# A change to a kernel

A Trainium2 kernel in Tile for eight cores. Each change is traced through the code before it is run; then its result is given, and at the end why.

## The inputs

From the reference program:

~~~python
kernel_name = 'mk_xattn_ffn_d1_seqx_r4_16de3d'
~~~

The reference program's inputs, by name, type and shape, before any split over the cores:

~~~text
x: bfloat16 [4, 512, 512]
ctx_2048: bfloat16 [4, 1024, 512]
mask_1xSxS2_ff0: bfloat16 [1, 512, 1024]
L0_xattn_Wq: bfloat16 [512, 2048]
L0_xattn_bq: bfloat16 [2048]
L0_xattn_Wk: bfloat16 [512, 512]
L0_xattn_bk: bfloat16 [512]
L0_xattn_Wv: bfloat16 [512, 512]
L0_xattn_bv: bfloat16 [512]
L0_xattn_Wo: bfloat16 [2048, 512]
L0_xattn_qn_w: bfloat16 [128]
L0_xattn_kn_w: bfloat16 [128]
L0_ffn_w_gate: bfloat16 [2048, 512]
L0_ffn_w_up: bfloat16 [2048, 512]
L0_ffn_w_down: bfloat16 [512, 2048]
~~~

## The kernel

This version passes the check below.

~~~python
import math
from contextlib import ExitStack
import concourse.bass as bass
import concourse.tile as tile
from concourse import mybir
from concourse.libnrt import (
    PhysicalAddress,
    get_dma_mask_from_physical,
    logical_to_physical_core_id,
)
from concourse.masks import make_identity
F32 = mybir.dt.float32
BF16 = mybir.dt.bfloat16
I32 = mybir.dt.int32
I16 = mybir.dt.int16
ALU = mybir.AluOpType
ACT = mybir.ActivationFunctionType
AX = mybir.AxisListType
ENG = mybir.EngineType
GROUPS = [list(range(8))]
MAGIC = 12582912.0
BMAGIC = 192.0
FFN_ELEMS = 2048 * 512
W_LIMIT = 4.0
M_LIMIT = 20.0
VW = 130
VOFF = 2048
KVW = VOFF + 16 * VW
PARTS = [(0, 256), (256, 384), (384, 512)]
def input_shard_spec():
    ab = ("core_a", "core_b")
    all8 = ("core_a", "core_b", "hbm")
    return {
        "x": (ab, "hbm", None),
        "ctx_2048": (ab, "hbm", None),
        "mask_1xSxS2_ff0": (None, "hbm", None),
        "L0_ffn_w_gate": (all8, None),
        "L0_ffn_w_up": (all8, None),
        "L0_ffn_w_down": (None, all8),
    }
def kernel(tc: tile.TileContext, ins: dict, outs: list) -> None:
    nc = tc.nc
    x, ctx, mask = ins["x"], ins["ctx_2048"], ins["mask_1xSxS2_ff0"]
    Wq, Wk, Wv, Wo = (ins["L0_xattn_" + n] for n in ("Wq", "Wk", "Wv", "Wo"))
    bq, bk, bv = (ins["L0_xattn_" + n] for n in ("bq", "bk", "bv"))
    qn, kn = ins["L0_xattn_qn_w"], ins["L0_xattn_kn_w"]
    wg, wu, wd = (ins["L0_ffn_" + n] for n in ("w_gate", "w_up", "w_down"))
    out = outs[0]
    with ExitStack() as es:
        cp = es.enter_context(tc.tile_pool(name="const", bufs=1))
        wp = es.enter_context(tc.tile_pool(name="work", bufs=2))
        ps = es.enter_context(tc.tile_pool(name="ps", bufs=1, space=bass.MemoryType.PSUM))
        def ps_s():
            return ps.tile([128, 2, 512], F32, name="s", tag="s", bufs=2)
        def ps_o(shape=(128, 512), dt=F32):
            return ps.tile(list(shape), dt, name="o", tag="o", bufs=3)
        def ps_t(shape=(128, 8, 128), dt=BF16):
            return ps.tile(list(shape), dt, name="t", tag="t", bufs=1)
        def w2k(name):
            return wp.tile([128, 4, 256], BF16, name=name, tag="pe", bufs=4)
        def pm2k(name):
            return wp.tile([128, 4, 256], BF16, name=name, tag="pm", bufs=3)
        def f4k(shape, name):
            return wp.tile(list(shape), F32, name=name, tag="f4", bufs=4)
        def t1k(shape, name):
            return wp.tile(list(shape), BF16, name=name, tag="t1", bufs=4)
        es.enter_context(tc.manual_schedule(engines={ENG.PE, ENG.Activation, ENG.DVE, ENG.SP}))
        wk_s = cp.tile([128, 4, 512], BF16, name="wk_s")
        wv_s = cp.tile([128, 4, 512], BF16, name="wv_s")
        x_n = cp.tile([128, 2, 512], BF16, name="x_n")
        wq_s = cp.tile([128, 4, 2048], BF16, name="wq_s", tag="b16")
        m_n = cp.tile([128, 2, 2, 512], BF16, name="m_n", tag="m4")
        w_n = [cp.tile([128, 1024], BF16, name=f"w_n{i}") for i in range(3)]
        vec_n = cp.tile([26, 128], BF16, name="vec_n")
        def row(v):
            return v[:].rearrange("(h d) -> h d", d=128)
        ctxT = cp.tile([128, 4, 512], BF16, name="ctxT", tag="cT")
        em = cp.tile([128, 8, 256], BF16, name="em", tag="c4")
        xl = cp.tile([128, 2, 512], BF16, name="xl")
        xT = cp.tile([128, 2, 4, 128], BF16, name="xT")
        wk_v = Wk[:, :].rearrange("(c p) n -> p c n", p=128)
        nc.scalar.dma_start(out=wk_s[:, 0, :], in_=wk_v[:, 0, :])
        nc.scalar.dma_start(out=wk_s[:, 1, :], in_=wk_v[:, 1, :])
        nc.scalar.dma_start(out=wk_s[:, 2:4, :], in_=wk_v[:, 2:4, :])
        nc.scalar.dma_start(out=vec_n[24:25, :], in_=row(qn))
        nc.gpsimd.dma_start(out=vec_n[0:16, :], in_=row(bq))
        nc.gpsimd.dma_start(out=vec_n[20:24, :], in_=row(bv))
        nc.gpsimd.dma_start(out=vec_n[16:20, :], in_=row(bk))
        nc.gpsimd.dma_start(out=vec_n[25:26, :], in_=row(kn))
        nc.scalar.preload_act_table_set("natural_log_exp_and_others")
        for lo, hi in ((0, 1), (1, 4)):
            nc.sync.dma_start_transpose(out=ctxT[:, lo:hi, :], in_=ctx[0, :, lo * 128:hi * 128])
        nc.sync.dma_start(out=x_n[:], in_=x[0, :, :].rearrange("(t p) n -> p t n", p=128))
        nc.sync.dma_start(out=wv_s[:], in_=Wv[:, :].rearrange("(c p) n -> p c n", p=128))
        wq_v = Wq[:, :].rearrange("(c p) n -> p c n", p=128)
        def load_wq(g):
            nc.sync.dma_start(out=wq_s[:, :, g * 512:(g + 1) * 512], in_=wq_v[:, :, g * 512:(g + 1) * 512])
        load_wq(0)
        half = nc.sync.partition_id() % 2
        for b, lo in enumerate((half * 512, (1 - half) * 512)):
            nc.sync.dma_start_transpose(out=em[:, b * 4:(b + 1) * 4, :], in_=mask[0, :, bass.ds(lo, 512)])
        ident = cp.tile([128, 128], BF16, name="ident")
        make_identity(nc, ident[:])
        onesm = cp.tile([128, 128], BF16, name="onesm")
        nc.vector.memset(onesm[:], 1.0 / 128.0)
        onesf = cp.tile([128, 128], F32, name="onesf")
        nc.vector.memset(onesf[:], 1.0)
        neghalf = cp.tile([128, 1], F32, name="neghalf")
        nc.vector.memset(neghalf[:], -0.5)
        eps6 = cp.tile([128, 1], F32, name="eps6")
        nc.vector.memset(eps6[:], 1e-6)
        eps5 = cp.tile([128, 1], F32, name="eps5")
        nc.vector.memset(eps5[:], 1e-5)
        magic = cp.tile([128, 1], F32, name="magic")
        nc.vector.memset(magic[:], MAGIC)
        lnsc = cp.tile([128, 1], F32, name="lnsc")
        nc.vector.memset(lnsc[:], -0.5 * math.log(128.0))
        kv = [cp.tile([128, KVW], BF16, name=f"kv{i}") for i in range(2)]
        def kT(j):
            return kv[j][:, 0:2048].rearrange("p (g e) -> p g e", g=4)
        def vv(j):
            return kv[j][:, VOFF:KVW].rearrange("p (t g c) -> p t g c", t=4, g=4)
        nc.gpsimd.memset(vv(0)[:, :, :, 128:130], 1.0)
        warm = ps_t((128, 128), F32)
        def warm_up(n):
            for _ in range(n):
                nc.tensor.matmul(warm[:], lhsT=onesm[:], rhs=onesm[:], start=True, stop=True)
        warm_up(22)
        st = cp.tile([128, 2, 6], F32, name="st")
        mv = cp.tile([128, 2, 2], F32, name="mv")
        rs = cp.tile([128, 2], F32, name="rs")
        wqk = cp.tile([128, 1], F32, name="wqk")
        vec = cp.tile([128, 26], F32, name="vec")
        def x_stats(t):
            nc.vector.bn_stats(out=st[:, t, :], in_=x_n[:, t, :])
            nc.vector.bn_aggr(out=mv[:, t, :], in_=st[:, t, :])
        def x_rstd():
            nc.scalar.activation(out=rs[:], in_=mv[:, :, 1], func=ACT.Ln, bias=eps5[:], scale=1.0)
            nc.scalar.activation(out=rs[:], in_=rs[:], func=ACT.Exp, scale=-0.5)
        ksq = cp.tile([128, 4, 512], BF16, name="ksq", tag="b6")
        kps = {}
        def k_proj(c):
            for g in (2, 3, 0, 1):
                if c == 0:
                    kps[g] = ps_s()[:, 0, :] if g < 2 else ps_o()[:]
                nc.tensor.matmul(kps[g], lhsT=wk_s[:, c, g * 128:(g + 1) * 128], rhs=ctxT[:, c, :], start=(c == 0), stop=(c == 3))
        def k_square(g):
            nc.scalar.activation(out=ksq[:, g, :], in_=kps[g], func=ACT.Square, bias=vec[:, 16 + g:17 + g], scale=1.0)
        def k_store(g):
            nc.vector.tensor_scalar(out=kT(0)[:, g, :], in0=kps[g], scalar1=vec[:, 16 + g:17 + g], scalar2=wqk[:], op0=ALU.add, op1=ALU.mult)
        kr = cp.tile([128, 16], BF16, name="kr")
        def k_ssq():
            ss = ps_o((128, 16), F32)
            for j in range(16):
                nc.tensor.matmul(ss[:, j:j + 1], lhsT=ksq[:, j // 4, (j % 4) * 128:(j % 4 + 1) * 128], rhs=onesm[:, 0:1], start=True, stop=True)
            kl = wp.tile([128, 16], F32, name="kl", bufs=1)
            nc.scalar.activation(out=kl[:], in_=ss[:], func=ACT.Ln, bias=eps6[:], scale=1.0)
            nc.scalar.activation(out=kr[:], in_=kl[:], func=ACT.Exp, bias=lnsc[:], scale=-0.5)
        def k_mul(gp):
            bc = ps_s()
            for j in range(8):
                nc.tensor.matmul(bc[:, j // 4, (j % 4) * 128:(j % 4 + 1) * 128], lhsT=kr[:, gp * 8 + j:gp * 8 + j + 1].broadcast_to([128, 128]), rhs=ident[:], start=True, stop=True)
            kk = kv[0][:, gp * 1024:(gp + 1) * 1024]
            nc.vector.tensor_mul(out=kk, in0=bc[:].rearrange("p a b -> p (a b)"), in1=kk)
        def v_proj(t):
            s = ps_o()
            for c in range(4):
                nc.tensor.matmul(s[:], lhsT=ctxT[:, c, t * 128:(t + 1) * 128], rhs=wv_s[:, c, :], start=(c == 0), stop=(c == 3))
            sv = s[:].rearrange("p (g d) -> p g d", g=4)
            nc.scalar.copy(out=vv(0)[:, t, :, 0:128], in_=sv)
        def xl_norm(t):
            nc.vector.tensor_scalar(out=xl[:, t, :], in0=x_n[:, t, :], scalar1=mv[:, t, 0:1], scalar2=rs[:, t:t + 1], op0=ALU.subtract, op1=ALU.mult)
        wst = cp.tile([128, 3], F32, name="wst")
        wb = [cp.tile([128, 1024], BF16, name=f"wb{i}") for i in range(3)]
        def w_sum(i):
            nc.vector.tensor_reduce(out=wst[:, i:i + 1], in_=w_n[i][:], axis=AX.X, op=ALU.add, apply_absolute_value=True)
        def exp_mask(b):
            emb = em[:, :, b * 128:(b + 1) * 128]
            nc.scalar.activation(out=emb, in_=emb, func=ACT.Exp)
        for c in range(4):
            k_proj(c)
            if c == 1:
                vt = ps_t((128, 26))
                nc.tensor.transpose(vt[:], vec_n[:], ident[0:26, 0:26])
                nc.vector.tensor_copy(out=vec[:], in_=vt[:])
                nc.vector.tensor_mul(out=wqk[:], in0=vec[:, 24:25], in1=vec[:, 25:26])
        x_stats(0)
        x_stats(1)
        k_square(2)
        x_rstd()
        k_square(3)
        v_proj(0)
        k_square(0)
        k_square(1)
        k_store(2)
        xl_norm(0)
        xl_norm(1)
        k_store(3)
        k_store(0)
        v_proj(1)
        nc.sync.dma_start_transpose(out=xT[:].rearrange("p t c q -> p (t c) q"), in_=xl[:].rearrange("p t n -> p (t n)"))
        load_wq(1)
        nc.sync.dma_start_transpose(out=w_n[0][:].rearrange("p (c f) -> p c f", c=4), in_=wg[:, :])
        nc.sync.dma_start_transpose(out=w_n[1][:].rearrange("p (c f) -> p c f", c=4), in_=wu[:, :])
        load_wq(2)
        nc.sync.dma_start_transpose(out=w_n[2][:].rearrange("p (j d) -> p j d", j=2), in_=wd[:, :])
        load_wq(3)
        k_store(1)
        v_proj(2)
        k_ssq()
        v_proj(3)
        k_mul(0)
        k_mul(1)
        exp_mask(0)
        exp_mask(1)
        QT = cp.tile([128, 16, 256], BF16, name="QT", tag="b8a")
        qb01 = cp.tile([128, 2, 4, 256], BF16, name="qb01")
        qr = cp.tile([128, 4, 8], BF16, name="qr")
        qbs, sqs, late = {}, {}, []
        def q_half(g, jp):
            if jp == 0:
                if g == 2:
                    late.append(cp.tile([128, 2, 4, 256], BF16, name="qb23", tag="cT"))
                qbs[g] = late[0][:, g - 2, :, :] if g >= 2 else qb01[:, g, :, :]
            qb = qbs[g]
            q = ps_o((128, 2, 256))
            for j in range(2):
                h = g * 4 + jp * 2 + j
                for c in range(4):
                    nc.tensor.matmul(q[:, j, :], lhsT=wq_s[:, c, h * 128:(h + 1) * 128], rhs=xT[:, :, c, :], start=(c == 0), stop=(c == 3))
            for j in range(2):
                h = g * 4 + jp * 2 + j
                if (g, jp) in ((1, 1), (3, 0)):
                    nc.vector.tensor_scalar_add(out=qb[:, jp * 2 + j, :], in0=q[:, j, :], scalar1=vec[:, h:h + 1])
                else:
                    nc.scalar.activation(out=qb[:, jp * 2 + j, :], in_=q[:, j, :], func=ACT.Identity, bias=vec[:, h:h + 1], scale=1.0)
        def q_square(g):
            sq = w2k("sq")
            eng = nc.gpsimd if g >= 2 else nc.vector
            eng.tensor_mul(out=sq[:], in0=qbs[g], in1=qbs[g])
            sqs[g] = sq
        def q_proj(g):
            q_half(g, 0)
            q_half(g, 1)
            q_square(g)
        def q_ssq(g):
            sq = sqs.pop(g)
            ss = ps_t((128, 8), F32)
            for j in range(8):
                nc.tensor.matmul(ss[:, j:j + 1], lhsT=sq[:, j // 2, (j % 2) * 128:(j % 2 + 1) * 128], rhs=onesm[:, 0:1], start=True, stop=True)
            ql = wp.tile([128, 8], F32, name="ql", tag="nl", bufs=3)
            nc.scalar.activation(out=ql[:], in_=ss[:], func=ACT.Ln, bias=eps6[:], scale=1.0)
            nc.scalar.activation(out=qr[:, g, :], in_=ql[:], func=ACT.Exp, scale=-0.5)
        def q_mul(g, t):
            bc = ps_t((128, 4, 128), F32)
            for j in range(4):
                nc.tensor.matmul(bc[:, j, :], lhsT=qr[:, g, j * 2 + t:j * 2 + t + 1].broadcast_to([128, 128]), rhs=ident[:], start=True, stop=True)
            q = slice(t * 128, (t + 1) * 128)
            nc.vector.tensor_mul(out=QT[:, g * 4:g * 4 + 4, q], in0=bc[:], in1=qbs[g][:, :, q])
        w_sum(0)
        q_proj(0)
        with tc.collective(replica_groups=GROUPS, shared_outs=[kv[1][:]], sems=1, alternate_barrier_sems=True) as cc:
            for arm in tc.SwitchCoreId([ENG.Pool], n=128):
                me = arm.pa.phys
                other = me ^ 1
                pa = PhysicalAddress.from_phys(other)
                cc.remote_dma(kv[1][:], kv[0][:], remote_sem=cc.sems[0], pid=pa.pnc, routing_id=pa.rid, dma_engine_mask=get_dma_mask_from_physical(me, other))
            cc.wait_inc(cc.sems[0], 16, acquire=[kv[1][:]])
        mx = cp.tile([128, 2, 512], BF16, name="mx", tag="s2")
        rmx = cp.tile([128, 3], F32, name="rmx")
        bad = cp.tile([128, 3], BF16, name="bad")
        cnt = cp.tile([128, 1], F32, name="cnt")
        flag = cp.tile([128, 1], I32, name="flag")
        def bound_check():
            yield
            for t in range(2):
                nc.vector.tensor_scalar(out=mx[:].rearrange("p t e -> p (t e)"), in0=m_n[:, t, :, :].rearrange("p b e -> p (b e)"), scalar1=1.0, scalar2=-3.0e38, op0=ALU.mult, op1=ALU.max, accum_out=rmx[:, t:t + 1])
                yield
            nc.vector.tensor_copy(out=rmx[:, 2:3], in_=wqk[:])
            yield
            nc.vector.tensor_mul(out=rmx[:], in0=rmx[:], in1=rmx[:])
            yield
            nc.vector.tensor_scalar(out=bad[:, 0:2], in0=rmx[:, 0:2], scalar1=M_LIMIT * M_LIMIT, scalar2=None, op0=ALU.is_gt)
            yield
            nc.vector.tensor_scalar(out=bad[:, 2:3], in0=rmx[:, 2:3], scalar1=W_LIMIT * W_LIMIT, scalar2=None, op0=ALU.is_gt)
            yield
            bt = ps_o((128, 3), F32)
            nc.tensor.matmul(bt[:], lhsT=onesm[:], rhs=bad[:], start=True, stop=True)
            yield
            nc.vector.tensor_reduce(out=cnt[:], in_=bt[:], axis=AX.X, op=ALU.max)
            yield
            nc.vector.tensor_scalar(out=flag[:], in0=cnt[:], scalar1=0.0, scalar2=None, op0=ALU.is_gt)
        chk = bound_check()
        def step(it):
            next(it, None)
        step(chk)
        q_half(1, 0)
        w_sum(1)
        q_half(1, 1)
        q_ssq(0)
        q_half(2, 0)
        q_mul(0, 0)
        q_square(1)
        q_half(2, 1)
        q_square(2)
        w_sum(2)
        wall = cp.tile([128, 8, 3], F32, name="wall")
        with tc.collective(replica_groups=GROUPS, shared_outs=[wall[:]], sems=1) as cc:
            inc = cc.remote_dma_broadcast_einops(wall[:], wst[:], remote_sem=cc.sems[0], repeat="R p f -> S p R f")
            cc.wait_inc(cc.sems[0], inc, acquire=[wall[:]])
        wsum = cp.tile([128, 3], F32, name="wsum")
        wmean = cp.tile([128, 3], F32, name="wmean")
        wscale = cp.tile([128, 3], F32, name="wscale")
        wsend = cp.tile([128, 2048], BF16, name="wsend", tag="b6")
        wsend_d = cp.tile([128, 1024], BF16, name="wsend_d")
        def w_total():
            nc.vector.tensor_reduce(out=wsum[:], in_=wall[:].rearrange("p r f -> p f r"), axis=AX.X, op=ALU.add)
        def w_means():
            wtp = ps_t((128, 3), F32)
            nc.tensor.matmul(wtp[:], lhsT=onesf[:], rhs=wsum[:], start=True, stop=True)
            nc.vector.tensor_scalar(out=wmean[:], in0=wtp[:], scalar1=1.0 / FFN_ELEMS, scalar2=1e-5, op0=ALU.mult, op1=ALU.max)
            nc.vector.reciprocal(out=wscale[:], in_=wmean[:])
        def w_round(i):
            nc.gpsimd.tensor_scalar(out=wb[i][:], in0=w_n[i][:], scalar1=wscale[:, i:i + 1], scalar2=BMAGIC, op0=ALU.mult, op1=ALU.add)
        def w_clip(i):
            nc.vector.tensor_scalar(out=wb[i][:], in0=wb[i][:], scalar1=BMAGIC + 1.0, scalar2=BMAGIC - 1.0, op0=ALU.min, op1=ALU.max)
        def w_store(i):
            dst = wsend[:, i * 1024:(i + 1) * 1024] if i < 2 else wsend_d[:]
            nc.gpsimd.tensor_scalar_sub(out=dst, in0=wb[i][:], scalar1=BMAGIC)
        OT = cp.tile([128, 32, 128], BF16, name="OT", tag="b8b")
        xqT = cp.tile([128, 2, 4, 128], BF16, name="xqT")
        x1s = [cp.tile([128, 512], F32, name=f"x1_{t}") for t in range(2)]
        agus = [cp.tile([128, 2], F32, name=f"agu_{t}") for t in range(2)]
        def scal(name):
            return wp.tile([128, 1], F32, name=name, tag=name, bufs=2)
        xos = {}
        def wo_part(t, lo, hi, first=0, last=16):
            if lo == first:
                xos[t] = ps_t((128, 512), F32)[:] if t == 0 else ps_s()[:, 0, :] if last == 8 else ps_o()[:]
            for h in range(lo, hi):
                nc.tensor.matmul(xos[t], lhsT=OT[:, h * 2 + t, :], rhs=wo_s[:, h, :], start=(h == first), stop=(h == last - 1), skip_group_check=True)
        xqs = {}
        def ln2(t, off, base):
            x1, agu = x1s[t], agus[t]
            nc.vector.tensor_add(out=x1[:], in0=xos.pop(t), in1=base)
            yield
            st2 = wp.tile([128, 6], F32, name="st2")
            mv2 = wp.tile([128, 2], F32, name="mv2")
            nc.vector.bn_stats(out=st2[:], in_=x1[:])
            yield
            nc.vector.bn_aggr(out=mv2[:], in_=st2[:])
            yield
            d = f4k((128, 512), "d")
            if off:
                nc.gpsimd.tensor_scalar(out=d[:], in0=x1[:], scalar1=mv2[:, 0:1], scalar2=None, op0=ALU.subtract)
            else:
                nc.vector.tensor_scalar_sub(out=d[:], in0=x1[:], scalar1=mv2[:, 0:1])
            v2, zr = scal("v2"), scal("zr")
            nc.vector.tensor_scalar(out=v2[:], in0=mv2[:, 1:2], scalar1=1.0 + 1e-6, scalar2=1e-11, op0=ALU.mult, op1=ALU.add)
            nc.gpsimd.tensor_tensor(out=zr[:], in0=v2[:], in1=neghalf[:], op=ALU.pow)
            yield
            am, qs = scal("am"), scal("qs")
            nc.vector.tensor_reduce(out=am[:], in_=d[:], axis=AX.X, op=ALU.max, apply_absolute_value=True)
            yield
            nc.vector.tensor_scalar(out=am[:], in0=am[:], scalar1=1e-5 * math.sqrt(1e-11), scalar2=1.0 / 127.0, op0=ALU.max, op1=ALU.mult)
            yield
            nc.vector.reciprocal(out=qs[:], in_=am[:])
            yield
            dq = f4k((128, 512), "dq")
            nc.vector.tensor_scalar(out=dq[:], in0=d[:], scalar1=qs[:], scalar2=MAGIC, op0=ALU.mult, op1=ALU.add)
            az = scal("az")
            nc.vector.tensor_mul(out=az[:], in0=am[:], in1=zr[:])
            yield
            xqs[t] = dq
            nc.vector.tensor_scalar_mul(out=agu[:], in0=wmean[:, 0:2], scalar1=az[:])
        xtp = {}
        def low_half(word):
            return word[:].bitcast(BF16).rearrange("p (f two) -> p f two", two=2)[:, :, 0]
        def xq_transpose(t):
            xq = low_half(xqs.pop(t))
            tp = ps_t((128, 4, 128))
            for c in range(4):
                nc.tensor.transpose(tp[:, c, :], xq[:, c * 128:(c + 1) * 128], ident[:])
            xtp[t] = tp
        def xq_store(t):
            tp = xtp.pop(t)
            nc.vector.tensor_scalar(out=xqT[:, t, :, :], in0=tp[:].bitcast(I16), scalar1=127.0, scalar2=-128.0, op0=ALU.min, op1=ALU.max)
        W = cp.tile([128, 8, 2048], BF16, name="W")
        WD = cp.tile([128, 8, 1024], BF16, name="WD")
        def w_gather(dst, src):
            with tc.collective(replica_groups=GROUPS, shared_outs=[dst[:]], sems=1) as cc:
                inc = cc.remote_dma_broadcast_einops(dst[:], src[:], remote_sem=cc.sems[0], repeat="R p f -> S p R f")
                cc.wait_inc(cc.sems[0], inc, acquire=[dst[:]])
        blocks = [(t, g, b) for t in range(2) for g in range(4) for b in range(4)]
        NB = len(blocks)
        sts, pes, pms, accs = {}, {}, {}, {}
        def scores(k):
            t, g, b = blocks[k]
            s = ps_s()
            for i in range(2):
                e = b * 2 + i
                nc.tensor.matmul(s[:, i, :], lhsT=kT(e // 4)[:, g, (e % 4) * 128:(e % 4 + 1) * 128], rhs=QT[:, g * 4:g * 4 + 4, t * 128:(t + 1) * 128], start=True, stop=True)
            pe = w2k("pe")
            nc.scalar.activation(out=pe[:].rearrange("p a b -> p (a b)"), in_=s[:].rearrange("p a b -> p (a b)"), func=ACT.Exp)
            pes[k] = pe
        def masked(k):
            t, g, b = blocks[k]
            pm = pm2k("pm")
            nc.vector.tensor_mul(
                out=pm[:].rearrange("p a b -> p (a b)").rearrange("p (i h q) -> p i h q", i=2, h=4),
                in0=pes.pop(k)[:].rearrange("p a b -> p (a b)").rearrange("p (i h q) -> p i h q", i=2, h=4),
                in1=em[:, 2 * b:2 * b + 2, t * 128:(t + 1) * 128].unsqueeze(2).broadcast_to([128, 2, 4, 128]))
            pms[k] = pm
        def values(k):
            t, g, b = blocks[k]
            if b == 0:
                accs[t, g] = [ps_o((128, 2, VW)) for _ in range(2)]
            pm = pms.pop(k)[:].rearrange("p a b -> p (a b)").rearrange("p (i h q) -> p i h q", i=2, h=4)
            for h in range(4):
                for i in range(2):
                    e = b * 2 + i
                    nc.tensor.matmul(accs[t, g][h // 2][:, h % 2, 0:129], lhsT=pm[:, i, h, :], rhs=vv(e // 4)[:, e % 4, g, 0:129], start=(b == 0 and h % 2 == 0 and i == 0), stop=(b == 3 and i == 1), skip_group_check=True)
        ons, otp = {}, {}
        def normalise(t, g, hp):
            if hp == 0:
                ons[t, g] = t1k((128, 4, 128), "on")
            o, on = accs[t, g][hp], ons[t, g]
            rc = wp.tile([128, 2, 1], F32, name="rc", bufs=4)
            nc.vector.reciprocal(out=rc[:], in_=o[:, :, 128:129])
            nc.vector.tensor_mul(out=on[:, 2 * hp:2 * hp + 2, :], in0=o[:, :, 0:128], in1=rc[:].broadcast_to([128, 2, 128]))
        def o_transpose(t, g, tp=None):
            on = ons.pop((t, g))
            tp = ps_t((128, 4, 128)) if tp is None else tp
            for h in range(4):
                nc.tensor.transpose(tp[:, h, :], on[:, h, :], ident[:])
            otp[t, g] = tp
        def o_flip(g):
            on = ons.pop((0, g))
            dst = OT[:].rearrange("p (h t) q -> p t h q", t=2)[:, 0, 4 * g:4 * g + 4, :]
            nc.sync.dma_start_transpose(out=dst, in_=on[:].rearrange("p h d -> p (h d)"))
        def o_bias(g):
            dst = OT[:].rearrange("p (h t) q -> p t h q", t=2)[:, 0, 4 * g:4 * g + 4, :]
            nc.gpsimd.tensor_scalar_add(out=dst, in0=dst, scalar1=vec[:, 20 + g:21 + g])
        def o_store(t, g):
            tp = otp.pop((t, g))
            if (t, g) in ((0, 3), (1, 0), (1, 1), (1, 2)):
                nc.scalar.activation(out=OT[:, g * 8 + t:g * 8 + 8:2, :], in_=tp[:], func=ACT.Identity, bias=vec[:, 20 + g:21 + g], scale=1.0)
            else:
                nc.vector.tensor_scalar_add(out=OT[:, g * 8 + t:g * 8 + 8:2, :], in0=tp[:], scalar1=vec[:, 20 + g:21 + g])
        fillers = {}
        def at(k, fn):
            fillers.setdefault(k, []).append(fn)
        early, first = {}, {}
        def pre(k, fn):
            early.setdefault(k, []).append(fn)
        def lead(k, fn):
            first.setdefault(k, []).append(fn)
        recv = cp.tile([128, 2, 8, 512], BF16, name="recv")
        at(18, lambda: nc.vector.memset(recv[:, 0, 0, 0:1], 0.0))
        for k, g in ((1, 2), (3, 3)):
            at(k, lambda g=g: q_ssq(g))
        for k, g, t in ((2, 2, 0), (5, 3, 0), (9, 0, 1), (10, 1, 1), (13, 2, 1), (17, 3, 1)):
            at(k, lambda g=g, t=t: q_mul(g, t))
        pre(6, lambda: w_total())
        at(7, lambda: w_means())
        for i in range(3):
            at(7, lambda i=i: w_round(i))
        for k, g in ((9, 0), (13, 1), (18, 2), (22, 3)):
            pre(k, lambda g=g: o_bias(g))
        for i, (kc, kst) in enumerate(((10, 10), (14, 14), (18, 18))):
            pre(kc, lambda i=i: w_clip(i))
            pre(kst, lambda i=i: w_store(i))
        at(17, lambda: w_gather(W, wsend))
        at(20, lambda: w_gather(WD, wsend_d))
        for k, t, g in ((25, 1, 0), (26, 1, 1), (29, 1, 2)):
            at(k, lambda k=k, t=t, g=g: o_transpose(t, g, ps_o((128, 4, 128), BF16) if k == 25 else None))
            lead(k + 1, lambda t=t, g=g: o_store(t, g))
        for g in range(4):
            at(4 * g + 4, lambda g=g: o_flip(g))
        for q in range(4):
            at(20 + q, lambda q=q: wo_part(0, q * 4, q * 4 + 4))
        for k in (21, 22, 22, 22, 23, 23):
            pre(k, lambda: step(chk))
        at(23, lambda: step(chk))
        for k in (24, 25):
            pre(k, lambda: step(chk))
        ln2_0 = ln2(0, True, x_n[:, 0, :])
        pre(24, lambda: step(ln2_0))
        for k in (25, 26, 26):
            pre(k, lambda: step(ln2_0))
        at(29, lambda: step(ln2_0))
        for k in (30, 30, 31, 31):
            pre(k, lambda: step(ln2_0))
        for q in range(2):
            at(30 + q, lambda q=q: wo_part(1, q * 4, q * 4 + 4, last=8))
        scores(0)
        q_ssq(1)
        q_half(3, 0)
        masked(0)
        scores(1)
        q_half(3, 1)
        q_square(3)
        wo_s = cp.tile([128, 16, 512], BF16, name="wo_s", tag="b16")
        wo_v = Wo[:, :].rearrange("(h p) n -> p h n", p=128)
        for q in range(2):
            nc.sync.dma_start(out=wo_s[:, q * 8:(q + 1) * 8, :], in_=wo_v[:, q * 8:(q + 1) * 8, :])
        m_v = mask[0, :, :].rearrange("(t p) e -> p t e", p=128)
        nc.sync.dma_start(out=m_n[:, :, 0, :], in_=m_v[:, :, bass.ds(half * 512, 512)])
        nc.sync.dma_start(out=m_n[:, :, 1, :], in_=m_v[:, :, bass.ds((1 - half) * 512, 512)])
        q_mul(1, 0)
        for k in range(NB):
            for fn in first.get(k, []):
                fn()
            if k + 2 < NB:
                scores(k + 2)
            if k + 1 < NB:
                masked(k + 1)
            for fn in early.get(k, []):
                fn()
            if k % 4 == 0 and k > 0:
                normalise(*blocks[k - 1][:2], 1)
            ahead = k in (12, 16, 24, 30, 31)
            for fn in fillers.get(k, []) if ahead else []:
                fn()
            values(k)
            if k % 4 == 3:
                normalise(*blocks[k][:2], 0)
            for fn in [] if ahead else fillers.get(k, []):
                fn()
        def exact_attention(t):
            for h in range(16):
                g = h // 4
                s = ps_s()
                for j in range(2):
                    nc.tensor.matmul(s[:, j, :], lhsT=QT[:, h, t * 128:(t + 1) * 128], rhs=kT(j)[:, g, :], start=True, stop=True)
                sm = f4k((128, 2, 512), "sm")
                nc.vector.tensor_add(out=sm[:], in0=s[:], in1=m_n[:, t, :, :])
                nmx, den, rden = scal("nmx"), scal("den"), scal("rden")
                nc.vector.tensor_reduce(out=nmx[:], in_=sm[:].rearrange("p a b -> p (a b)"), axis=AX.X, op=ALU.max)
                nc.vector.tensor_scalar_mul(out=nmx[:], in0=nmx[:], scalar1=-1.0)
                p = w2k("p")
                nc.scalar.activation(out=p[:].rearrange("p a b -> p (a b)"), in_=sm[:].rearrange("p a b -> p (a b)"), func=ACT.Exp, bias=nmx[:], scale=1.0, accum_out=den[:])
                tp = ps_t()
                pf = p[:].rearrange("p a b -> p (a b)")
                for e in range(8):
                    nc.tensor.transpose(tp[:, e, :], pf[:, e * 128:(e + 1) * 128], ident[:])
                pT = pm2k("pT")
                nc.vector.tensor_copy(out=pT[:].rearrange("p a b -> p (a b)"), in_=tp[:].rearrange("p a b -> p (a b)"))
                o = ps_o((128, 128))
                pTf = pT[:].rearrange("p a b -> p (a b)")
                for e in range(8):
                    nc.tensor.matmul(o[:], lhsT=pTf[:, e * 128:(e + 1) * 128], rhs=vv(e // 4)[:, e % 4, g, 0:128], start=(e == 0), stop=(e == 7))
                nc.vector.reciprocal(out=rden[:], in_=den[:])
                on = t1k((128, 128), "onx")
                nc.vector.tensor_scalar_mul(out=on[:], in0=o[:], scalar1=rden[:])
                ot = ps_t((128, 128))
                nc.tensor.transpose(ot[:], on[:], ident[:])
                nc.vector.tensor_scalar_add(out=OT[:, h * 2 + t, :], in0=ot[:], scalar1=vec[:, 20 + g:21 + g])
        nc.gpsimd.memset(recv[:].rearrange("p a b c -> p (a b c)").bitcast(F32), 0.0)
        cc = es.enter_context(tc.collective(replica_groups=GROUPS, shared_outs=[recv[:]], sems=2 + len(PARTS), alternate_barrier_sems=True))
        out_v = out[:, :, :].flatten_outer_dims().rearrange("(r t p) d -> p r t d", p=128, t=2)
        sends = []
        def send_all():
            for arm in tc.SwitchCoreId([ENG.Pool, ENG.SP], n=256):
                rank = arm.logical % 8
                base = arm.logical - rank
                tgt = logical_to_physical_core_id(base % 128, arm.node_id_4, trn_type="TRN2")
                pa = PhysicalAddress.from_phys(tgt)
                mask = get_dma_mask_from_physical(arm.pa.phys, tgt)
                if not rank:
                    cc.wait_entry_barrier(synchronizes=[])
                for sem, (t, lo, hi, yo, store) in zip(cc.sems, sends):
                    if rank:
                        cc.remote_dma(recv[:, t, rank, lo:hi], yo, remote_sem=sem, pid=pa.pnc, routing_id=pa.rid, dma_engine_mask=mask)
                    else:
                        nc.gpsimd.tensor_copy(out=recv[:, t, 0, lo:hi], in_=yo)
                        cc.wait_inc(sem, 80, acquire=[recv[:, t, :, lo:hi]])
                        if store is not None:
                            nc.sync.dma_start(out=out_v[:, :, t, store:hi], in_=recv[:, t, :, store:hi])
            sends.clear()
        hbs = [
            QT[:].rearrange("p h q -> p (h q)").bitcast(F32).rearrange("p (n f) -> p n f", n=4),
            OT[:].rearrange("p h q -> p (h q)").bitcast(F32).rearrange("p (n f) -> p n f", n=4),
        ]
        hsts = [cp.tile([128, 2, 4], F32, name=f"hst_{t}") for t in range(2)]
        hqs = [scal(f"hqs{t}") for t in range(2)]
        hdqs = [scal(f"hdq{t}") for t in range(2)]
        hTs, hTt = {}, {}
        gus, sgs, hss_ = {}, {}, {}
        def gate_up(t, n, apart=False, mid=None):
            if apart:
                sg_ps, up = ps_o()[:], ps_s()[:, 1, :]
            else:
                s = ps_s()
                sg_ps, up = s[:, 0, :], s[:, 1, :]
            for gu in range(2):
                if gu and mid:
                    mid()
                for c in range(4):
                    nc.tensor.matmul(up if gu else sg_ps, lhsT=xqT[:, t, c, :], rhs=W[:, 2 * n:2 * n + 2, gu * 1024 + c * 256: gu * 1024 + (c + 1) * 256], start=(c == 0), stop=(c == 3))
            sg = f4k((128, 512), "sg")
            nc.scalar.activation(out=sg[:], in_=sg_ps, func=ACT.Silu, scale=agus[t][:, 0:1])
            gus[t, n], sgs[t, n] = up, sg
        def h_mul(t, n):
            hb = hbs[t][:, n, :]
            nc.vector.scalar_tensor_tensor(out=hb, in0=gus.pop((t, n)), scalar=agus[t][:, 1:2], in1=sgs.pop((t, n))[:], op0=ALU.mult, op1=ALU.mult)
        def h_max(t, n):
            nc.vector.tensor_reduce(out=hsts[t][:, 1, n:n + 1], in_=hbs[t][:, n, :], axis=AX.X, op=ALU.max, apply_absolute_value=True)
        def h_sq(t, n):
            hs = t1k((128, 512), "hs")
            nc.scalar.activation(out=hs[:], in_=hbs[t][:, n, :], func=ACT.Square, accum_out=hsts[t][:, 0, n:n + 1])
        hMs = [scal(f"hM{t}") for t in range(2)]
        def h_scale(t, dequant=False, meanwhile=None):
            hM = hMs[t]
            hss, hv, hr = scal("hss"), scal("hv"), scal("hr")
            nc.vector.tensor_reduce(out=hM[:], in_=hsts[t][:, 1, :], axis=AX.X, op=ALU.max)
            if dequant:
                nc.vector.tensor_reduce(out=hss[:], in_=hsts[t][:, 0, :], axis=AX.X, op=ALU.add)
            nc.vector.tensor_scalar(out=hM[:], in0=hM[:], scalar1=1e-8, scalar2=1.0 / 127.0, op0=ALU.max, op1=ALU.mult)
            if meanwhile:
                meanwhile()
            if dequant:
                nc.vector.tensor_scalar(out=hv[:], in0=hss[:], scalar1=1.0 / 2048.0, scalar2=1e-6, op0=ALU.mult, op1=ALU.add)
            nc.vector.reciprocal(out=hqs[t][:], in_=hM[:])
            def rest():
                if not dequant:
                    nc.vector.tensor_reduce(out=hss[:], in_=hsts[t][:, 0, :], axis=AX.X, op=ALU.add)
                    nc.vector.tensor_scalar(out=hv[:], in0=hss[:], scalar1=1.0 / 2048.0, scalar2=1e-6, op0=ALU.mult, op1=ALU.add)
                nc.gpsimd.tensor_tensor(out=hr[:], in0=hv[:], in1=neghalf[:], op=ALU.pow)
                nc.vector.tensor_mul(out=hdqs[t][:], in0=hMs[t][:], in1=wmean[:, 2:3])
                return lambda: nc.vector.tensor_mul(out=hdqs[t][:], in0=hdqs[t][:], in1=hr[:])
            return rest
        has = {}
        def h_magic(t, n, act):
            ha = f4k((128, 512), "ha")
            if act:
                nc.scalar.activation(out=ha[:], in_=hbs[t][:, n, :], func=ACT.Identity, scale=hqs[t][:], bias=magic[:])
            else:
                nc.vector.tensor_scalar(out=ha[:], in0=hbs[t][:, n, :], scalar1=hqs[t][:], scalar2=MAGIC, op0=ALU.mult, op1=ALU.add)
            has[t, n] = ha
        tps = {}
        def h_transpose(t, n):
            hq = low_half(has.pop((t, n)))
            tp = ps_o((128, 4, 128), BF16)
            for c in range(4):
                nc.tensor.transpose(tp[:, c, :], hq[:, c * 128:(c + 1) * 128], ident[:])
            tps[t, n] = tp
        def h_clip(t, n):
            hTs[t, n] = hTt[t][:, n, :, :]
            nc.vector.tensor_scalar(out=hTs[t, n], in0=tps.pop((t, n))[:].bitcast(I16), scalar1=127.0, scalar2=-128.0, op0=ALU.min, op1=ALU.max)
        def down(t, n, y, lo, hi, start, stop):
            for c in range(4):
                kk = n * 4 + c
                R, jj = kk // 2, kk % 2
                nc.tensor.matmul(y, lhsT=hTs[t, n][:, c, :], rhs=WD[:, R, jj * 512 + lo: jj * 512 + hi], start=(start and c == 0), stop=(stop and c == 3), skip_group_check=True)
        hTt[0] = cp.tile([128, 4, 4, 128], BF16, name="hT0", tag="c4")[:]
        hTt[1] = m_n[:].rearrange("p t b e -> p (t b e)").rearrange("p (n c q) -> p n c q", n=4, c=4)
        yo0 = cp.tile([128, 512], BF16, name="yo0")
        yo1 = cp.tile([128, 512], BF16, name="yo1")
        def result(t, yo, y, lo, hi, store):
            nc.vector.scalar_tensor_tensor(out=yo[:, lo:hi], in0=y, scalar=hdqs[t][:], in1=x1s[t][:, lo:hi], op0=ALU.mult, op1=ALU.add)
            sends.append((t, lo, hi, yo[:, lo:hi], store))
        def finish(ln2_1, wo_rest=None):
            nc.scalar.preload_act_table_set("silu_and_others")
            cc.rebase()
            gate_up(0, 0)
            if wo_rest:
                wo_rest()
            h_mul(0, 0)
            gate_up(0, 1)
            for _ in range(4):
                step(ln2_1)
            gate_up(0, 2)
            h_sq(0, 0)
            h_mul(0, 1)
            for _ in range(4):
                step(ln2_1)
            h_mul(0, 2)
            step(ln2_1)
            gate_up(0, 3, mid=lambda: xq_transpose(1))
            xq_store(1)
            h_sq(0, 1)
            h_max(0, 0)
            gate_up(1, 0)
            h_sq(0, 2)
            h_max(0, 1)
            h_mul(0, 3)
            h_max(0, 2)
            h_max(0, 3)
            rest0 = h_scale(0)
            h_sq(0, 3)
            h_mul(1, 0)
            gate_up(1, 1)
            h_magic(0, 0, True)
            h_magic(0, 1, False)
            h_max(1, 0)
            h_mul(1, 1)
            gate_up(1, 2)
            h_transpose(0, 1)
            h_transpose(0, 0)
            h_magic(0, 2, True)
            h_magic(0, 3, False)
            fin0 = rest0()
            h_clip(0, 1)
            h_mul(1, 2)
            h_clip(0, 0)
            h_max(1, 1)
            h_max(1, 2)
            gate_up(1, 3, True)
            h_transpose(0, 3)
            h_transpose(0, 2)
            h_sq(1, 0)
            h_sq(1, 1)
            h_mul(1, 3)
            h_sq(1, 2)
            h_clip(0, 3)
            h_max(1, 3)
            h_clip(0, 2)
            h_sq(1, 3)
            fin1 = h_scale(1, True)()
            y0s = [ps_t((128, 512), F32)[:, 0:256], ps_s()[:, 0, 0:256]]
            half = [(0, 256), (256, 512)]
            def down0(p, n, start=False, stop=False):
                lo, hi = half[p]
                down(0, n, y0s[p], lo, hi, start, stop)
            for n in (0, 1):
                for p in range(2):
                    down0(p, n, start=n == 0)
            down0(0, 3)
            down0(0, 2, stop=True)
            down0(1, 3)
            h_magic(1, 0, False)
            h_magic(1, 1, True)
            fin0()
            h_transpose(1, 0)
            result(0, yo0, y0s[0], 0, 256, 0)
            h_clip(1, 0)
            down0(1, 2, stop=True)
            h_magic(1, 2, False)
            h_magic(1, 3, True)
            h_transpose(1, 1)
            h_clip(1, 1)
            ys = [ps_s()[:, 0, :], ps_t((128, 512), F32)[:], ps_o()[:]]
            parts = [(ys[p][:, 0:hi - lo], lo, hi) for p, (lo, hi) in enumerate(PARTS)]
            def down1(p, n):
                y, lo, hi = parts[p]
                down(1, n, y, lo, hi, n == 0, n == 3)
            for p in range(3):
                down1(p, 0)
            result(0, yo0, y0s[1], 256, 512, 256)
            h_transpose(1, 2)
            h_clip(1, 2)
            h_transpose(1, 3)
            h_clip(1, 3)
            fin1()
            for p, store in enumerate((0, None, 256)):
                for n in range(1, 4):
                    down1(p, n)
                result(1, yo1, *parts[p], store)
            send_all()
        xq_transpose(0)
        xq_store(0)
        normalise(1, 3, 1)
        nc.vector.tensor_add(out=x1s[1][:], in0=xos.pop(1), in1=x_n[:, 1, :])
        unsafe = nc.values_load(flag[0:1, 0:1], engines=[ENG.PE, ENG.Activation, ENG.DVE, ENG.Pool, ENG.SP], min_val=0, max_val=1)
        with tc.If(unsafe == 0, preferred_fallthrough_block=True) as fast:
            wo_part(1, 8, 12, first=8)
            o_transpose(1, 3)
            o_store(1, 3)
            finish(ln2(1, False, x1s[1][:]), lambda: wo_part(1, 12, 16, first=8))
        with fast.Else():
            for t in range(2):
                exact_attention(t)
            wo_part(0, 0, 16)
            for _ in ln2(0, False, x_n[:, 0, :]):
                pass
            xq_transpose(0)
            xq_store(0)
            wo_part(1, 0, 16)
            finish(ln2(1, False, x_n[:, 1, :]))
~~~

## The check

Each version is built for the chip and then run in the instruction-level simulator with its race detector on. The run must end, and the outputs must be finite and agree with the reference within bounds. A version can fail by a data race, a semaphore race, a deadlock, NaN or inf, wrong values, a read of memory that it has not written, or a refusal by the build. The simulator fills memory that was never written with NaN and refuses most reads of bytes that still belong to an earlier tile. Tile gives a tile its slot at its first write; tiles of one tag take their slots in the order in which the code first writes them, while other ready work may be reordered; a deadlock over slots is found when the kernel is built. The race detector takes semaphore waits and drains, with what follows from them, as order. Queue order serves between TensorE's matmuls and transposes, except in the row-tile case below; on another engine it does not order a compute instruction's write after an earlier compute instruction's read, whatever the distance. It also counts as data races, when nothing orders them, two engines on one PSUM bank and 32-partition quadrant, reads included; two matmuls from different row tiles of one tiling mode into one bank and quadrant; and two Pool instructions in which different Q7 cores both read or both write the same 16 partitions, the cores being counted from each operand's start partition. A wait on an engine's compute instruction covers its earlier compute instructions. Most reads of SBUF or PSUM bytes last written under another tensor's name are refused, padding included.

## Change 1, to the kernel above

~~~diff
--- before.py
+++ after.py
@@ -459,7 +459,7 @@
         at(18, lambda: nc.vector.memset(recv[:, 0, 0, 0:1], 0.0))
         for k, g in ((1, 2), (3, 3)):
             at(k, lambda g=g: q_ssq(g))
-        for k, g, t in ((2, 2, 0), (5, 3, 0), (9, 0, 1), (10, 1, 1), (13, 2, 1), (17, 3, 1)):
+        for k, g, t in ((2, 2, 0), (5, 3, 0), (9, 0, 1), (13, 1, 1), (17, 2, 1), (21, 3, 1)):
             at(k, lambda g=g, t=t: q_mul(g, t))
         pre(6, lambda: w_total())
         at(7, lambda: w_means())
~~~

### Trace

1. The diff has one hunk. In the filler table that calls `q_mul(g, t)`, three entries move: `(10, 1, 1)` becomes `(13, 1, 1)`, `(13, 2, 1)` becomes `(17, 2, 1)`, `(17, 3, 1)` becomes `(21, 3, 1)`. Touched: PSUM tag "t" (bufs=1), `qr`, `qbs[g]`, and `QT[:, g*4:g*4+4, 128:256]`. No shape or semaphore count changes.

2. Who reads the moved QT columns? `blocks` lists t outermost, then g, then b, so block k = 16t + 4g + b. `scores(k)` reads `QT[:, g*4:g*4+4, t*128:(t+1)*128]`. For t=1: g=0 is first read by scores(16), g=1 by scores(20), g=2 by scores(24), g=3 by scores(28). In the main loop, trip k issues `scores(k + 2)` near its start, so these are written in trips 14, 18, 22 and 26.

3. When are the writes? Trip 9 writes (0,1), before trip 14. Trip 13 writes (1,1), before trip 18. Trip 17 writes (2,1), before trip 22. Trip 21 writes (3,1), before trip 26. Fillers run inside the trip, whether ahead of or after `values(k)`; 13, 17 and 21 are not in `ahead`, so they come after `values`. Each write precedes its first read by five trips in code order, so Tile records read after write.

4. Do the sources survive that long? `qbs[1]` is `qb01`, untagged, bufs=1, own slot. `qbs[2]` and `qbs[3]` are slices of `qb23`, tag "cT", shared with `ctxT`. No later tile carries tag "cT", so qb23 stays. `qr` is untagged and its columns are written by q_ssq(0..3), the last at k=3. `ident` is constant. Sources are intact at trip 21.

5. QT is also seen through `hbs[0]`, a bitcast of the same tile, written by h_mul(0, n) in `finish`, after the loop. The last QT read is scores(31) in trip 29, or `exact_attention`. The new write at 21 is earlier than both.

6. Tag "t" has one slot, so the order of its tiles matters. Could a tile of tag "t" still be live when a moved `bc` is first written? Tiles around the move: k=7 w_means `wtp`, 9 q_mul(0,1), 13 q_mul(1,1), 17 q_mul(2,1), then k=20 `wo_part(0, 0, 4)`, which takes `ps_t((128, 512), F32)` as `xos[0]` and accumulates at trips 20, 21, 22, 23. Its reader is `ln2(0...)`, whose first step is pre(24).

7. Now trip 21: the list `fillers[21]` is filled in registration order. The q_mul loop registers before the wo_part loop, so trip 21 runs q_mul(3,1) first, then `wo_part(0, 4, 8)`. q_mul(3,1) asks for a new tag "t" tile with xos[0] already written at trip 20 and still to be written at 21, 22, 23 and read at 24.

8. Can the slot be released before? The release of xos[0] depends on all its accessors, including the matmuls of `wo_part(0, 4, 8)`, `(8,12)`, `(12,16)` and the `nc.vector.tensor_add(out=x1[:], in0=xos.pop(t), in1=base)` at trip 24. The tile `bc` needs that slot at its first write, the PE matmul in q_mul(3,1). PE is in `manual_schedule`, so its instructions keep code order: that matmul stands before the wo_part matmuls of trips 21 to 23 on the same queue.

9. Cycle: bc's matmul waits for the release of xos[0]; that release waits for the add at trip 24; the add waits for wo_part matmuls; these stand behind bc's matmul on PE. Does some second slot break it? `ps_t` gives `tag="t", bufs=1`, so none does. PSUM by tag: s two tiles of 4 KiB, o three of 2 KiB, t one of 2 KiB, 16 KiB total: eight banks, no spare.

10. The other moves: trip 13's bc comes after 9's is read by its DVE multiply; between 13 and 17 no tag "t" tile is opened; at 17, q_mul(2,1) closes through its multiply before xos[0] at 20. Next tag "t" use after xos[0] is o_transpose at 26 (25 uses `ps_o`), past the add at 24. In the old table q_mul(3,1) sat at 17, clear of xos[0]. Only trip 21 collides.

11. Forecast: the certain fault is the slot cycle on tag "t" between q_mul(3,1) at trip 21 and xos[0], held across trips 20 to 24 with PE in fixed order. It does not depend on timing, and slot deadlocks are found when the kernel is built. No data fault is met earlier.

Verdict before the run: it deadlocks (chance of passing: 3 in 100).

### Result

The version deadlocked.

~~~text
concourse.bass_interp.DeadlockException: Deadlock detected!
Tile t_1087 (needed by I-1088, InstMatmult from kernel.py::257) is waiting for a slot of tag 't' (without tag= or offset=, a tile's tag is its name) of pool 'ps' (bufs=1); all of that tag's slots are held by t_1066.
If the tiles on a line above must be live at the same time, raise bufs= for their tag or give some of them another tag.
Core 0, ins I-1089, InstMatmult from kernel.py::257 deadlocked waiting for instruction I-1088, InstMatmult from kernel.py::257 to start in instruction I-1089
Core 0, ins I-1090, InstMatmult from kernel.py::257 deadlocked waiting for instruction I-1089, InstMatmult from kernel.py::257 to start in instruction I-1090
Core 0, ins I-1092, InstTensorTensor from kernel.py::259 deadlocked waiting for instruction I-1089, InstMatmult from kernel.py::257 to complete in instruction I-1092
Core 0, ins I-1092, InstTensorTensor from kernel.py::259 deadlocked waiting for instruction I-1090, InstMatmult from kernel.py::257 to complete in instruction I-1092
Core 0, ins I-1092, InstTensorTensor from kernel.py::259 deadlocked waiting for instruction I-1088, Inst
~~~

## Trying a fix

Steps 7 to 9 found this fault: t_1087 is the `bc` of `q_mul(3, 1)`, needed by I-1088 at kernel.py::257, and t_1066 is likely `xos[0]`. The printed message is cut. The entry (21, 3, 1) needs a trip between 17 and 20; 19 keeps it later than before.

~~~diff
--- before.py
+++ after.py
@@ -460,5 +460,5 @@
         for k, g in ((1, 2), (3, 3)):
             at(k, lambda g=g: q_ssq(g))
-        for k, g, t in ((2, 2, 0), (5, 3, 0), (9, 0, 1), (13, 1, 1), (17, 2, 1), (21, 3, 1)):
+        for k, g, t in ((2, 2, 0), (5, 3, 0), (9, 0, 1), (13, 1, 1), (17, 2, 1), (19, 3, 1)):
             at(k, lambda g=g, t=t: q_mul(g, t))
         pre(6, lambda: w_total())
~~~

At trip 19 the slot of tag "t" was last used by `q_mul(2, 1)` at 17, whose multiply stands earlier on DVE. The multiply of `q_mul(3, 1)` then frees it before `wo_part(0, 0, 4)` at trip 20, and QT is written well before `scores(28)` in trip 26. No tile or count is added. The small remaining risk is a second fault hidden by the deadlock, for instance in the later order of the multiplies on DVE. Chance of passing: 95 in 100.

The patched version passed the check.

The run confirms that `q_mul(3, 1)` at trip 19 clears the deadlock and that no second fault shows in the check; the patched version was not run on a chip. The patch cures the fault and gives up two of that entry's four trips of delay. "needs a trip between 17 and 20" is too narrow: trip 17 is clear too, and so by the code are trip 20, where `q_mul(3, 1)` is registered ahead of `wo_part(0, 0, 4)`, and trips 24 and 25, after the add in `pre(24)`.

## Why change 1 failed

The rule, from the code and the message: a tile that needs a one-slot tag cannot be first written, on an engine in code order, ahead of work that the slot's holder still needs. Before the change, `(17, 3, 1)` protected these lines: group 3's tile was used up before `wo_part(0, 0, 4)` opened its own in trip 20.

On a chip. The build stops while the instructions are being ordered, so no program exists and nothing reaches a chip.

The trace in hindsight. Steps 6 to 9 decided it, and they hold. The recount agrees: scores(28) is issued in trip 26, five trips after 21, and the tags sum to 8 + 6 + 2 = 16 KiB.

The result settles the question of step 8, whether the slot could free early: it did not. The numbers in the message fit `xos[0]` as the holder: between t_1066 and t_1087 the code creates the four matmuls of `wo_part(0, 0, 4)`, then in trip 21 the three tiles and four instructions of `scores(23)` and `masked(22)`, one step of `chk` and the eight matmuls of `values(21)`, 20 in all. Step 10's claim that only trip 21 collides is borne out by the patched version, which keeps `q_mul` in trips 9, 13 and 17 and moves only the last entry. That version also ran with the QT writes of groups 1 and 2 as late as the change put them, as steps 2 and 3 argued. A QT write in trip 21 was not reached by any run.

To carry over. When a change moves a call that opens a tile of a one-slot PSUM tag, list every tile of that tag with its first write and last read, and check that the call does not fall inside another's span on an engine whose order is fixed.
